# A change to a kernel

A Trainium2 kernel in raw Bass. Each change is traced through the code before it is run; then its result is given, and at the end why.

## The inputs

From the reference program:

~~~python
kernel_name = 'mk_adj_preln_d4_adj_r2_c59c73'
~~~

The reference program's inputs, by name, type and shape:

~~~text
x: float32 [64, 128, 128]
adj: int32 [64, 128, 128]
nodemask: float32 [64, 128]
L0_gnn_W: float32 [128, 128]
L0_gnn_b: float32 [128]
L0_gnn_a: float32 [256]
L1_gnn_W1: float32 [128, 128]
L1_gnn_b1: float32 [128]
L1_gnn_W2: float32 [128, 128]
L1_gnn_b2: float32 [128]
L1_gnn_Wu: float32 [128, 256]
L1_gnn_bu: float32 [128]
L2_gnn_W: float32 [128, 128]
L2_gnn_a_w: float32 [8, 256]
L2_gnn_a_b: float32 [8]
L3_gnn_W1: float32 [64, 128]
L3_gnn_b1: float32 [64]
L3_gnn_g1: float32 [64]
L3_gnn_be1: float32 [64]
L3_gnn_W2: float32 [1, 64]
L3_gnn_b2: float32 [1]
L3_gnn_Wg: float32 [128, 128]
L3_gnn_bg: float32 [128]
L3_gnn_gg: float32 [128]
L3_gnn_beg: float32 [128]
L3_gnn_Wt: float32 [128, 256]
L3_gnn_bt: float32 [128]
~~~

## The kernel

This version passes the check below. Parts that the changes do not touch are left out, as marked.

~~~python
from contextlib import ExitStack
import numpy as np
import concourse.bass as bass
from concourse import mybir
ALU = mybir.AluOpType
ACT = mybir.ActivationFunctionType
F32 = mybir.dt.float32
BF16 = mybir.dt.bfloat16
I32 = mybir.dt.int32
AX = mybir.AxisListType
B, N, C = 64, 128, 128
G = 4
QUADS = B // G
QC = G * N
# ... lines 15 to 23 left out
HID = C // 2
BIAS = 12
MAXED = (0, 2)
def done(n):
    return n + 1 + BIAS
def constants():
# ... lines 30 to 41 left out
    slab, half, step, node = np.meshgrid(MAXED, range(2), range(8), range(N), indexing="ij")
    other = (node + 1 + 8 * slab + 32 * half + step) % N
    ends = (np.arange(N)[:, None] == node.reshape(1, -1)) * 1.0 + (np.arange(N)[:, None] == other.reshape(1, -1))
# ... lines 45 to 57 left out
def build(nc, a, out):
    with ExitStack() as ctx:
        k = Parts()
        k.a = a
        k.sb = lambda c, name, shape, dt: c.enter_context(nc.sbuf_tensor(name, shape, dt))
        k.ps = lambda c, name, shape, dt=F32: c.enter_context(nc.psum_tensor(name, shape, dt))
        k.sem = lambda name: ctx.enter_context(nc.semaphore(name))
        sb = lambda name, shape, dt=F32: k.sb(ctx, name, shape, dt)
# ... lines 66 to 91 left out
        k.wgT = sb("l3_wgT", [C, C])
        k.wtT = sb("l3_wtT", [C, 2, C])
        k.bt = sb("l3_bt_bc", [N, C])
# ... lines 95 to 101 left out
def phase_load(nc, k, a):
    with ExitStack() as ctx:
# ... lines 104 to 112 left out
        ps = k.ps(ctx, "w_ps", [N, 8, 512])
        loaded, turned, copied, folded, spread = (k.sem(n) for n in (
            "w_loaded", "w_turned", "w_copied", "w_folded", "w_spread"))
        n_load = [0]
        DEPTH = 4
        ring = k.sb(ctx, "adj_ring", [N, DEPTH, QC], I32)
# ... lines 119 to 131 left out
        with nc.Block() as block:
            @block.sync
            def _(sp):
                def load(dst, src):
                    sp.dma_start(dst, src).then_inc(loaded, 16)
                    n_load[0] += 1
# ... lines 138 to 166 left out
            def _(act):
                for g in range(QUADS):
                    if g >= DEPTH:
                        act.wait_ge(masked, g - DEPTH + 1)
                        act.wait_ge(x_in[g % DEPTH], 16 * (g // DEPTH))
                    act.dma_start(ring[:, g % DEPTH, :].rearrange("n (b c) -> n b c", c=N),
                                  a["adj"][g * G:(g + 1) * G].rearrange("b n m -> n b m")).then_inc(adj_in[g % DEPTH], 16)
                    act.dma_start(k.x[:, g * QC:(g + 1) * QC].rearrange("n (b c) -> n b c", c=C),
                                  a["x"][g * G:(g + 1) * G].rearrange("b n c -> n b c")).then_inc(x_in[g % DEPTH], 16)
            @block.tensor
            def _(pe):
                pe.wait_ge(loaded, 16 * n_load[0])
                for i, (_, rows, _) in enumerate(turns):
                    last = nc.tensor.transpose(ps[:, i // 4, (i % 4) * N:(i % 4) * N + rows], raw[0:rows, i, :],
                                               k.ident[0:rows, 0:rows])
                for s in (0, 1):
                    nc.tensor.transpose(ps[:, 3, s * HEADS:(s + 1) * HEADS], a2raw[:, s * C:(s + 1) * C],
                                        k.ident[0:HEADS, 0:HEADS])
                nc.tensor.transpose(ps[:, 3, N:N + B], nmraw[:, :], k.ident[0:B, 0:B]).then_inc(turned, 1)
                pe.wait_ge(copied, 1)
                nc.tensor.matmul(ps[:, 4, 0:2], w0T[:, :], acol[:, :], start=True, stop=True)
                nc.tensor.matmul(ps[:, 5, 0:2 * HEADS], l2wT[:, :], aT[:].rearrange("c s h -> c (s h)"), start=True, stop=True)
                nc.tensor.matmul(ps[:, 6, 0:2], b0mat[:, :], acol[:, :], start=True, stop=True).then_inc(folded, 1)
# ... lines 190 to 224 left out
def phase_norm(nc, k, layer):
    with ExitStack() as ctx:
        sb = lambda name: k.sb(ctx, f"n{layer}_{name}", [N, B], F32)
        msum, mdif, squares, within, apart, ve, sd = (sb(n) for n in (
            "mean_sum", "mean_dif", "squares", "within", "apart", "var_eps", "std"))
        halves, parts, eps_added, rooted = k.norm_sems
        with nc.Block() as block:
            @block.vector
            def _(dve):
                mean = (k.stats[:, :, 1], k.stats[:, :, 4])
                summed = (k.stats[:, :, 2], k.stats[:, :, 5])
# ... lines 236 to 248 left out
            def _(act):
                act.wait_ge(eps_added, layer + 1)
                nc.scalar.activation(sd[:, :], ve[:, :], ACT.Sqrt).then_inc(rooted, 1)
# ... lines 252 to 262 left out
def phase_gat(nc, k):
    phase_norm(nc, k, 0)
    with ExitStack() as ctx:
        sb = lambda name, shape, dt=F32: k.sb(ctx, "g_" + name, shape, dt)
# ... lines 267 to 276 left out
        psT, psH, psE, psD, psO = (k.ps(ctx, "g_" + n, [N, QC]) for n in ("psT", "psH", "psE", "psD", "psO"))
        sem = lambda name: k.sem("g_" + name)
        transposed, relued, h_mm, h_ready, e_mm, e_copied, leaky, negmax, expd = (sem(n) for n in (
            "transposed", "relued", "h_mm", "h_ready", "e_mm", "e_copied", "leaky", "negmax", "expd"))
        ex_turned, exT_ready, recip, scaled, out_mm, added = (sem(n) for n in (
# ... lines 282 to 293 left out
        with nc.Block() as block:
            @block.gpsimd
            def _(pool):
                for s in (k.centered, k.normed):
                    pool.sem_inc(s, BIAS)
                def step(g, p):
                    pool.wait_ge(transposed, done(g - 2))
                    normalize(nc, k, pool, xn[:, p, :], 0, g)
                with pool.Fori(0, QUADS // 2) as t:
                    for u in (0, 1):
                        step(2 * t + u, u)
            @block.tensor
            def _(pe):
# ... lines 307 to 314 left out
                def slot(g, p, exists):
# ... lines 316 to 349 left out
            def _(act):
# ... lines 351 to 356 left out
                def slot(g, p, exists):
# ... lines 358 to 375 left out
            def _(dve):
                for s in (h_ready, leaky, negmax, exT_ready, recip, scaled, added):
                    dve.sem_inc(s, BIAS)
                def slot(g, p, exists):
# ... lines 380 to 397 left out
                    if exists(4):
# ... lines 399 to 401 left out
                        for i in range(G):
                            xs = k.x[:, bass.ds((m * G + i) * C, C)]
# ... lines 404 to 422 left out
def phase_maxpass(nc, k):
    phase_norm(nc, k, 1)
    with ExitStack() as ctx:
        sb = lambda name, shape, dt=F32: k.sb(ctx, "m_" + name, shape, dt)
# ... lines 427 to 435 left out
        both = sb("both", [C, QC])
# ... lines 437 to 440 left out
        psF, psTT, psC, psU = (k.ps(ctx, "m_" + n, [N, QC]) for n in ("psF", "psTT", "psC", "psU"))
        psS = k.ps(ctx, "m_psS", [N, 4, 512])
        sem = lambda name: k.sem("m_" + name)
# ... lines 444 to 447 left out
        selected, reduced, merged, summed, mT_ready, u_mm, added = (sem(n) for n in (
# ... lines 449 to 452 left out
        def quads(eng, quad):
            quad(0, 0, False, True)
            with eng.Fori(0, QUADS // 2 - 1) as t:
                for u in (0, 1):
                    quad(2 * t + (u + 1), 1 - u, True, True)
            quad(QUADS - 1, 1, True, False)
        with nc.Block() as block:
            @block.sync
            def _(sp):
                sp.dma_start(sel[:, :], k.a["c_sel"]).then_inc(consts, 16)
                sp.dma_start(nhot[:, :], k.a["c_nhot"]).then_inc(consts, 16)
                sp.wait_ge(consts, 32)
            @block.gpsimd
            def _(pool):
                def step(g, p):
                    pool.wait_ge(transposed, done(g - 2))
                    normalize(nc, k, pool, xn[:, p, :], 1, g)
                with pool.Fori(0, QUADS // 2) as t:
                    for u in (0, 1):
                        step(2 * t + u, u)
# ... lines 473 to 593 left out
            def _(dve):
# ... lines 595 to 631 left out
                def update(g):
                    dve.wait_ge(u_mm, done(g))
                    xs = k.x[:, bass.ds(g * QC, QC)]
# ... lines 635 to 680 left out
def phase_heads(nc, k):
    phase_norm(nc, k, 2)
    with ExitStack() as ctx:
        sb = lambda name, shape, dt=F32: k.sb(ctx, "a_" + name, shape, dt)
# ... lines 685 to 706 left out
        psF, psA, psO = (k.ps(ctx, "a_" + n, [N, QC]) for n in ("psF", "psA", "psO"))
        psE = k.ps(ctx, "a_psE", [N, 2, HC])
        sem = lambda name: k.sem("a_" + name)
        grounded, consts, cleared, transposed, relued, h_mm, h_ready, s_mm, s_split = (sem(n) for n in (
            "grounded", "consts", "cleared", "transposed", "relued", "h_mm", "h_ready", "s_mm", "s_split"))
        placed, e_mm, e_copied, leaky, negmax, expd = (sem(n) for n in (
            "placed", "e_mm", "e_copied", "leaky", "negmax", "expd"))
        recip, scaled, att_mm, att_ready, out_mm, added = (sem(n) for n in (
# ... lines 715 to 728 left out
        with nc.Block() as block:
# ... lines 730 to 747 left out
            def _(pool):
# ... lines 749 to 752 left out
                def slot(g, p, i, behind, ahead):
                    n = g * G + i
                    if behind(3):
                        at = (i - 3) % G
                        pool.wait_ge(recip, done(n - 3))
                        per_head = ex[:, at, :].rearrange("n (h j) -> n h j", j=N)
                        nc.gpsimd.tensor_tensor(per_head, per_head, rz[:, at, :].unsqueeze(2).broadcast_to([N, HEADS, N]),
                                                ALU.mult).then_inc(scaled, 1)
                    if i == 1 and ahead(2):
                        normal(g + 2, p)
# ... lines 763 to 766 left out
            def _(pe):
# ... lines 768 to 780 left out
                def hidden(g):
# ... lines 782 to 785 left out
                def slot(g, p, i, behind, ahead):
# ... lines 787 to 822 left out
            def _(act):
# ... lines 824 to 829 left out
                def hidden(g, p):
# ... lines 831 to 833 left out
                def slot(g, p, i, behind, ahead):
                    n = g * G + i
                    if behind(2):
# ... lines 837 to 841 left out
                        for h in range(HEADS):
                            last = nc.scalar.activation(ex[:, at, b(h)], eu[:, i % 2, b(h)], ACT.Exp,
                                                        bias=nmx[:, i % 2, h:h + 1], accum_out=zs[:, at, h:h + 1])
# ... lines 845 to 857 left out
            def _(dve):
# ... lines 859 to 880 left out
                def finish(g):
                    dve.wait_ge(out_mm, done(g * G + (G - 1)))
                    xs = k.x[:, bass.ds(g * QC, QC)]
# ... lines 884 to 886 left out
                def slot(g, p, i, behind, ahead):
# ... lines 888 to 900 left out
                    if behind(1):
                        m = n - 1
                        dve.wait_ge(e_copied, done(m))
                        nc.vector.scalar_tensor_tensor(out=eu[:, odd, :], in0=psE[:, odd, :], scalar=0.01, in1=eu[:, odd, :],
                                                       op0=ALU.mult, op1=ALU.add).then_inc(leaky, 1)
                        dve.wait_ge(leaky, done(m))
                        dve.wait_ge(expd, done(m - 2))
                        nc.vector.tensor_reduce(nmx[:, odd, :], eu[:, odd, :].rearrange("n (h j) -> n h j", j=N), AX.X, ALU.max,
                                                negate=True).then_inc(negmax, 1)
# ... lines 910 to 915 left out
DUP = N + HID
SLABS = 4
DS = 8
HALF = DS * N
SC = 2 * HALF
NMAX = len(MAXED)
TAIL = HALF - HID
def phase_pairs(nc, k, a, out):
    phase_norm(nc, k, 3)
    with ExitStack() as ctx:
        hd = k.sb(ctx, "hd", [C, B * DUP + N], F32)
        alpha = k.sb(ctx, "p_alpha", [N, 1], F32)
        beta = k.sb(ctx, "p_beta", [N, 1], F32)
        diag0 = k.sb(ctx, "p_diag0", [N, 2 * N], F32)
# ... lines 930 to 944 stand in the diff
        hT = k.sb(ctx, "i_hT", [C, 2, QC], F32)
        rest = k.sb(ctx, "i_rest", [N, 2, G * HID], F32)
        psT, psY = k.ps(ctx, "i_psT", [N, QC]), k.ps(ctx, "i_psY", [N, 2, QC])
        sem = lambda name: k.sem("i_" + name)
        consts, transposed, relued, copied, y_mm, high_ready, rest_ready, mid_ready, low_ready = (sem(n) for n in (
            "consts", "transposed", "relued", "copied", "y_mm", "high_ready", "rest_ready", "mid_ready", "low_ready"))
        b = lambda i: slice(i * N, (i + 1) * N)
        part = lambda g, t: split[:, bass.ds(g * (G * 3 * HID), G * 3 * HID)].rearrange("n (b t o) -> n b t o", b=G, t=3)[:, :, t, :]
        rows = lambda v: v.rearrange("n (b o) -> n b o", o=HID)
        def quads(eng, step):
            with eng.Fori(0, QUADS // 2) as t:
                for u in (0, 1):
                    step(2 * t + u, u)
        with nc.Block() as block:
            @block.sync
            def _(sp):
                sp.dma_start(ends[:, :], k.a["c_ends"]).then_inc(consts, 16)
                sp.wait_ge(consts, 16)
            @block.gpsimd
            def _(pool):
                def step(g, p):
                    pool.wait_ge(transposed, done(g - 2))
                    normalize(nc, k, pool, xn[:, p, :], 3, g)
                quads(pool, step)
            @block.tensor
            def _(pe):
                for s in (transposed, y_mm):
                    pe.sem_inc(s, BIAS)
                def step(g, p):
                    pe.wait_ge(k.normed, normalized(3, g))
                    pe.wait_ge(relued, done(g - 1))
                    for i in range(G):
                        last = nc.tensor.transpose(psT[:, b(i)], xn[:, p, b(i)], k.ident[:, :])
                    last.then_inc(transposed, 1)
                    pe.wait_ge(relued, done(g))
                    pe.wait_ge(high_ready, done(g - 2))
                    pe.wait_ge(rest_ready, done(g - 2))
                    for i in range(G):
                        last = nc.tensor.matmul(psY[:, p, i * HID:(i + 1) * HID], hT[:, p, b(i)], k.p1T[:, :], start=True, stop=True)
                    last.then_inc(y_mm, 1)
                quads(pe, step)
            @block.scalar
            def _(act):
                for s in (relued, high_ready):
                    act.sem_inc(s, BIAS)
                def step(g, p):
                    act.wait_ge(transposed, done(g))
                    act.wait_ge(y_mm, done(g - 2))
                    act.wait_ge(copied, done(g - 2))
                    nc.scalar.activation(hT[:, p, :], psT[:, :], ACT.Relu).then_inc(relued, 1)
                    act.wait_ge(y_mm, done(g))
                    nc.scalar.activation(part(g, 0), rows(psY[:, p, 0:G * HID]), ACT.Copy, scale=-1.0).then_inc(high_ready, 1)
                quads(act, step)
            @block.vector
            def _(dve):
                for s in (copied, rest_ready, mid_ready, low_ready):
                    dve.sem_inc(s, BIAS)
                nc.vector.tensor_scalar(p1T2[:, :], k.p1T[:, :], 2.0, None, ALU.mult)
                def step(g, p):
                    dve.wait_ge(relued, done(g))
                    src = hT[:, p, :].rearrange("c (b n) -> c b n", n=N)
                    dst = hd[:, bass.ds(g * (G * DUP), G * DUP)].rearrange("c (b n) -> c b n", n=DUP)
                    nc.vector.tensor_copy(dst[:, :, 0:N], src)
                    nc.vector.tensor_copy(dst[:, :, N:DUP], src[:, :, 0:HID]).then_inc(copied, 1)
                    dve.wait_ge(high_ready, done(g))
                    dve.wait_ge(low_ready, done(g - 2))
                    nc.vector.scalar_tensor_tensor(out=rows(rest[:, p, :]), in0=rows(psY[:, p, 0:G * HID]), scalar=-1.0, in1=part(g, 0),
                                                   op0=ALU.mult, op1=ALU.subtract).then_inc(rest_ready, 1)
                    dve.wait_ge(rest_ready, done(g))
                    nc.vector.tensor_copy(part(g, 1), rows(rest[:, p, :])).then_inc(mid_ready, 1)
                    dve.wait_ge(mid_ready, done(g))
                    nc.vector.tensor_tensor(part(g, 2), rows(rest[:, p, :]), part(g, 1), ALU.subtract).then_inc(low_ready, 1)
                quads(dve, step)
def windows(hd, n, s):
    one = hd[:, bass.ds(n * DUP, N)]
    far = hd[:, bass.ds(n * DUP + (1 + DS * s), N)]
# ... lines 1021 to 1030 stand in the diff
        hsq = sb("hsq", [N, B * SLABS])
        tot = sb("tot", [N, 2])
        fold = sb("fold", [N, N])
        ones = sb("ones", [N, N])
        none = sb("none", [N, HID], BF16)
        weights = sb("weights", [N, 3, 3 * HID], BF16)
# ... lines 1037 to 1041 left out
        sem = lambda name: k.sem("v_" + name)
        cleared, consts, sub_done, psub_done, vabs_done, max_done, one_ready, w_mm, evacuated, squared, totals, folded, algebra, rooted, own_mm = (sem(n) for n in (
            "cleared", "consts", "sub_done", "psub_done", "vabs_done", "max_done", "one_ready", "w_mm", "evacuated", "squared", "totals", "folded", "algebra", "rooted", "own_mm"))
        weighed = sem("weighed")
        stored = [sem(f"stored{s}") for s in range(SLABS)]
# ... lines 1047 to 1055 left out
        with nc.Block() as block:
            @block.sync
            def _(sp):
                sp.dma_start(fold[:, :], k.a["c_fold"]).then_inc(consts, 16)
                sp.wait_ge(consts, 16)
                for s in range(SLABS):
                    sp.sem_inc(stored[s], 16)
                for m in range(B * SLABS):
# ... lines 1064 to 1069 stand in the diff
            def _(pool):
                for s in (weighed, psub_done):
                    pool.sem_inc(s, BIAS)
                def step(n, u):
                    pool.wait_ge(w_mm, done(n * SLABS - (2 * SLABS + 3)))
                    nc.gpsimd.tensor_copy(weights[:, u % 3, :], split[:, bass.ds(n * (3 * HID), 3 * HID)]).then_inc(weighed, 1)
                    one, far = windows(hd, n, SLABS - 1)
                    pool.wait_ge(vabs_done, done(2 * n - 1))
                    pool.wait_ge(w_mm, done((n - 2) * SLABS + 3))
                    nc.gpsimd.tensor_tensor(D[:, home(u, SLABS - 1), :].rearrange("c (h d i) -> c h d i", h=2, i=N), one, far,
                                            ALU.subtract).then_inc(psub_done, 1)
                graphs(pool, step)
            @block.vector
            def _(dve):
                for s in (sub_done, vabs_done, max_done, one_ready):
                    dve.sem_inc(s, BIAS)
# ... lines 1086 to 1089 left out
                def ahead(n, u):
                    nc.vector.tensor_copy(psX[:, u % 2, :], hd[:, bass.ds(n * DUP, N)]).then_inc(one_ready, 1)
                def step(n, u):
                    own = psX[:, u % 2, :].unsqueeze(1).unsqueeze(1).broadcast_to([C, 2, DS, N])
                    def larger(s):
                        dve.wait_ge(w_mm, done((n - 1) * SLABS + s // 2))
                        nc.vector.tensor_tensor(slab(s), own, windows(hd, n, s)[1], ALU.max).then_inc(max_done, 1)
# ... lines 1097 to 1143 left out
            def _(act):
                for s in (evacuated, squared):
                    act.sem_inc(s, BIAS)
                def step(n, u):
                    for at, s in enumerate(ORDER):
                        m = n * SLABS + at
                        buf = (u + at) % 3
                        act.wait_ge(w_mm, done(m))
                        act.wait_ge(stored[s], 16 * n + 16)
                        nc.scalar.activation(hid[:, s, :], psW[:, buf, :], ACT.Identity,
                                             accum_out=hsum[:, bass.ds(m, 1)]).then_inc(evacuated, 1)
                        act.wait_ge(squared, done(m - 2))
                        nc.scalar.activation(junk[:, at % 2, :], psW[:, buf, :], ACT.Square,
                                             accum_out=hsq[:, bass.ds(m, 1)]).then_inc(squared, 1)
                graphs(act, step)
                act.wait_ge(algebra, 5)
                nc.scalar.activation(v[:, 5:6], v[:, 4:5], ACT.Sqrt).then_inc(rooted, 1)
            @block.tensor
            def _(pe):
# ... lines 1163 to 1165 left out
                def step(n, u):
                    pe.wait_ge(weighed, done(n))
                    for at, s in enumerate(ORDER):
# ... lines 1169 to 1185 left out
                        for c in (0, 512):
                            for half in (0, 1):
                                w = width(c, half)
                                last = nc.tensor.matmul(psW[half * HID:half * HID + HID, buf, c:c + w], product[:, :],
                                                        D[:, home(u, s), half * HALF + c:half * HALF + c + w], start=s not in MAXED, stop=True)
                        last.then_inc(w_mm, 1)
                graphs(pe, step)
                pe.wait_ge(totals, 1)
                for part in (0, 1):
                    last = nc.tensor.matmul(psS[:, part:part + 1], fold[:, :], tot[:, part:part + 1], start=True, stop=True)
# ... lines 1196 to 1206 stand in the diff
        negbeta = sb("negbeta", [N, 1])
        linrows = sb("linrows", [N, 1])
        rowbias = sb("rowbias", [N, 1])
# ... lines 1210 to 1216 stand in the diff
        rz = sb("rz", [N, 2])
        ex = sb("ex", [N, 2, N])
        dg = sb("dg", [N, 2, N])
        attT = sb("attT", [N, 2, N])
# ... lines 1221 to 1227 stand in the diff
        rows_ready, turned, rot_ready, fwd_ready, m_mm, negmax, expd = (sem(n) for n in (
            "rows_ready", "turned", "rot_ready", "fwd_ready", "m_mm", "negmax", "expd"))
# ... lines 1230 to 1236 stand in the diff
        def graphs(eng, step):
            def peeled(n):
                step(n, n % 2, n // 2, *(0 <= n - lag < B for lag in range(LAGS)))
            for n in range(8):
                peeled(n)
            with eng.Fori(0, (B - 8) // 2) as t:
                for u in (0, 1):
                    step(2 * t + (u + 8), u, t + 4, *(True for lag in range(LAGS)))
            for n in range(B, B + LAGS - 1):
                peeled(n)
        slot = lambda p, s: 2 * p + s // 2
        with nc.Block() as block:
# ... lines 1249 to 1269 stand in the diff
                        sp.wait_ge(p0_mm, done(n))
                        load(2 * n + 4)
                        sp.wait_ge(affine_done, done(2 * n + 1))
                        load(2 * n + 5)
            @block.gpsimd
            def _(pool):
                pool.dma_start(dmask[:, :], k.a["c_dmask"]).then_inc(consts, 16)
                pool.dma_start(linrows[:, :], k.a["c_linrows"]).then_inc(consts, 16)
                for p in range(4):
# ... lines 1279 to 1294 stand in the diff
                nc.vector.memset(dg[:].rearrange("r p c -> r (p c)"), 1.0)
                nc.vector.tensor_tensor(coef[:, 0:1], alpha[:, :], w2, ALU.mult)
                nc.vector.tensor_tensor(coef[:, 1:2], beta[:, :], w2, ALU.mult)
                nc.vector.tensor_scalar(negbeta[:, :], beta[:, :], -1.0, None, ALU.mult)
                nc.vector.memset(place[:].rearrange("r m c -> r (m c)"), 0.0).then_inc(cleared, 1)
                dve.wait_ge(cleared, 1)
                for m, share in ((0, 0.99), (1, 1.0)):
                    nc.vector.tensor_scalar(place[0:HID, m, m:m + 1], k.pcol[0:HID, 3:4], share, None, ALU.mult)
                    nc.vector.tensor_scalar(place[HID:N, m, 2 + m:3 + m], k.pcol[HID:N, 3:4], share, None, ALU.mult)
                nc.vector.tensor_scalar(linear[0:HID, 0:1], coef[0:HID, 0:1], 0.01, None, ALU.mult)
                nc.vector.tensor_scalar(linear[HID:N, 2:3], coef[HID:N, 0:1], 0.01, None, ALU.mult)
                nc.vector.tensor_scalar(dg[:, 0, :], dg[:, 0, :], coef[:, 1:2], None, ALU.mult).then_inc(set_up, 1)
                dve.wait_ge(consts, 32)
                dve.wait_ge(unfolded, 1)
                nc.vector.scalar_tensor_tensor(out=rowbias[:, :], in0=psA[:, 1:2], scalar=linrows[:, 0:1], in1=k.pcol[:, 4:5],
                                               op0=ALU.mult, op1=ALU.add).then_inc(set_up, 1)
# ... lines 1311 to 1317 stand in the diff
                    if zero:
                        dve.wait_ge(loaded[slot(p, 1)], 16 * t + 16)
                        dve.wait_ge(p0_mm, done(n - 1))
                        nc.vector.tensor_scalar(hid[:, 1, :], h[:, slot(p, 1), 1, :], alpha[:, 0:1], negbeta[:, 0:1],
                                                ALU.mult, ALU.max).then_inc(vrelu_done, 1)
                    if two:
                        m = n - 2
                        dve.wait_ge(turned, done(m))
                        if four:
                            dve.wait_ge(written[p], 16 * (t - 1))
                        nc.vector.tensor_tensor(
                            rot[:, p, :].rearrange("i (s q d) -> i s q d", s=4, q=4),
                            psT[:, :].rearrange("i (d q s) -> i s q d", d=4, q=4)[:, 0:4],
                            dmask[:, :].rearrange("i (s q d) -> i s q d", s=4, q=4), ALU.mult).then_inc(rot_ready, 1)
                    if six:
                        m = n - 6
                        dve.wait_ge(expd, done(m))
                        dve.wait_ge(dg_ready, done(m - 2))
                        nc.vector.reciprocal(rz[:, p:p + 1], zs[:, p:p + 1]).then_inc(recip, 1)
                        dve.wait_ge(recip, done(m))
                        dve.wait_ge(att_mm, done(m - 2))
                        nc.vector.tensor_scalar(dg[:, p, :], k.ident[:, :], rz[:, p:p + 1], None, ALU.mult).then_inc(dg_ready, 1)
                    if five:
                        m = n - 5
                        dve.wait_ge(m_mm, done(m))
                        dve.wait_ge(expd, done(m - 2))
                        nc.vector.tensor_reduce(nmx[:, q:q + 1], psM[:, 0:N], AX.X, ALU.max, negate=True).then_inc(negmax, 1)
                    if zero:
                        leaky(n, 2)
                    if seven:
                        m = n - 7
                        dve.wait_ge(y_ready, done(m))
                        nc.vector.bn_stats(ystats[:, bass.ds(m, 1), :], hy[:, bass.ds(m * C, C)]).then_inc(counted, 1)
                    if six:
                        m = n - 6
                        dve.wait_ge(att_mm, done(m))
                        dve.wait_ge(y_mm, done(m - 2))
                        nc.vector.tensor_copy(attT[:, p, :], psA[:, 0:N]).then_inc(att_ready, 1)
                    if zero:
# ... lines 1357 to 1365 stand in the diff
                for s in (arelu_done, affine_done, rows_ready, expd, hg_ready, y_ready):
                    act.sem_inc(s, BIAS)
# ... lines 1368 to 1374 stand in the diff
                    if zero:
                        act.wait_ge(loaded[slot(p, 0)], 16 * t + 16)
                        act.wait_ge(p0_mm, done(n - 1))
                        nc.scalar.activation(hid[:, 0, :], h[:, slot(p, 0), 0, :], ACT.Relu, bias=beta[:, 0:1],
                                             scale=alpha[:, 0:1]).then_inc(arelu_done, 1)
                    if one:
                        m = n - 1
                        act.wait_ge(p1_mm, done(m))
                        act.wait_ge(turned, done(m - 1))
                        nc.scalar.activation(rows[:, :], psR[:, q, :], ACT.Identity, bias=rowbias[:, 0:1]).then_inc(rows_ready, 1)
                    if zero:
                        act.wait_ge(loaded[slot(p, 2)], 16 * t + 16)
                        affine(n, p, 2)
                    if seven:
                        m = n - 7
                        act.wait_ge(y_mm, done(m))
                        nc.scalar.activation(hy[:, bass.ds(m * C, C)], psA[:, 128:256], ACT.Identity,
                                             bias=k.pcol[:, 5:6]).then_inc(y_ready, 1)
                    if zero:
                        affine(n, p, 3)
                    if five:
                        m = n - 5
                        act.wait_ge(hg_mm, done(m))
                        act.wait_ge(y_mm, done(m - 2))
                        nc.scalar.activation(hg[:, q, :], psG[:, 0:C], ACT.Copy).then_inc(hg_ready, 1)
                        act.wait_ge(negmax, done(m))
                        act.wait_ge(att_mm, done(m - 2))
                        act.wait_ge(recip, done(m - 2))
                        nc.scalar.activation(ex[:, q, :], psM[:, 0:N], ACT.Exp, bias=nmx[:, q:q + 1],
                                             accum_out=zs[:, q:q + 1]).then_inc(expd, 1)
# ... lines 1405 to 1411 stand in the diff
                pe.wait_ge(set_up, 2)
                def first(n, p):
                    pe.wait_ge(rows_ready, done(n - 2))
                    pe.wait_ge(arelu_done, done(n))
                    pe.wait_ge(vrelu_done, done(n))
                    for q in range(4):
                        nc.tensor.matmul(psR[32 * q:32 * q + 32, p, :], place[:, 0, :], hid[:, q // 2, (q % 2) * 512:(q % 2) * 512 + 512],
                                         start=True, stop=False)
                    for q in range(4):
                        last = nc.tensor.matmul(psR[32 * q:32 * q + 32, p, :], linear[:, :],
                                                h[:, slot(p, 0), q // 2, (q % 2) * 512:(q % 2) * 512 + 512], start=False, stop=False)
                    last.then_inc(p0_mm, 1)
                def second(m, p):
# ... lines 1425 to 1431 stand in the diff
                    if one:
                        second(n - 1, q)
                    if five:
                        m = n - 5
                        pe.wait_ge(fwd_ready, done(m))
                        pe.wait_ge(expd, done(m - 1))
                        nc.tensor.matmul(psM[:, 0:N], k.ident[:, :], fwd[:, q, :], start=True, stop=False)
                        nc.tensor.matmul(psM[:, 0:N], fwd[:, q, :], k.ident[:, :], start=False, stop=False)
# ... lines 1440 to 1447 stand in the diff
                        pe.wait_ge(expd, done(m))
                        pe.wait_ge(y_ready, done(m - 1))
                        nc.tensor.matmul(psA[:, 0:N], ex[:, p, :], dg[:, p, :], start=True, stop=True).then_inc(att_mm, 1)
                    if zero:
                        first(n, p)
                    if one:
                        m = n - 1
                        pe.wait_ge(rows_ready, done(m))
                        pe.wait_ge(rot_ready, done(m - 1))
                        for d in range(4):
                            last = nc.tensor.transpose(psT[:, d * N:(d + 1) * N], rows[:, d * N:(d + 1) * N], k.ident[:, :])
                        last.then_inc(turned, 1)
                    if six:
                        m = n - 6
                        pe.wait_ge(att_ready, done(m))
# ... lines 1463 to 1482 stand in the diff
                for u in (0, 1):
                    step(2 * t + u, u, t)
# ... lines 1485 to 1491 stand in the diff
                    at[0] += 1
                    ins.then_inc(algebra, 1)
                    dve.wait_ge(algebra, at[0])
                c = lambda i: v[:, i:i + 1]
                gg, beg = k.pcol[:, 6:7], k.pcol[:, 7:8]
                link(nc.vector.bn_aggr(mv[:, :], ystats[:].rearrange("c b s -> c (b s)")))
                link(nc.vector.tensor_scalar(c(0), mv[:, 1:2], EPS, None, ALU.add))
                dve.wait_ge(rooted, 1)
# ... lines 1500 to 1503 left out
                def relu(g, p):
                    dve.wait_ge(scaled, done(g))
                    nc.vector.scalar_tensor_tensor(out=yn[:, p, :], in0=yn[:, p, :], scalar=0.01, in1=yn[:, p, :],
                                                   op0=ALU.mult, op1=ALU.max).then_inc(leaky, 1)
                def step(g, p, t, next=True):
# ... lines 1509 to 1536 stand in the diff
                act.wait_ge(algebra, 2)
                nc.scalar.activation(v[:, 1:2], v[:, 0:1], ACT.Sqrt).then_inc(rooted, 1)
                act.wait_ge(algebra, 6)
                def step(g, p, t):
                    act.wait_ge(u_mm, done(g - 2))
                    nc.scalar.activation(yn[:, p, :], hy[:, bass.ds(g * QC, QC)], ACT.Identity, bias=v[:, 5:6],
                                         scale=v[:, 3:4]).then_inc(scaled, 1)
                quads(act, step)
            @block.tensor
# ... lines 1546 to 1569 stand in the diff
        'L3_gnn_bt']
def kernel(**inputs):
    import numpy as _np
    import concourse.bacc as _bacc
    from concourse import mybir as _mybir
# ... lines 1575 to 1585 left out
~~~

## The check

Each version is built for the chip and then run in the instruction-level simulator with its race detector on. The run must end, and the outputs must be finite and agree with the reference within bounds. A version can fail by a data race, a semaphore race, a deadlock, NaN or inf, wrong values, a read of memory that it has not written, or a refusal by the build. The simulator fills memory that was never written with NaN and refuses most reads of bytes that still belong to an earlier tile.

## Change 1, to the kernel above

~~~diff
--- before.py
+++ after.py
@@ -930,15 +930,17 @@
         ystats = k.sb(ctx, "y_stats", [C, B, 6], F32)
         scratch = nc.dram_tensor("pair_scores", (4, N * 2 * N), F32).ap()
         hidden = nc.dram_tensor("pair_hidden", (B * SLABS, N, HALF), F32).ap()
+        ring = k.sb(ctx, "pair_ring", [N, SLABS + 1, SC], F32)
+        loaded = [k.sem(f"s_loaded{i}") for i in range(4)]
         with ExitStack() as hctx:
             split = k.sb(hctx, "p_split", [N, B * 3 * HID], BF16)
             ends = k.sb(hctx, "p_ends", [N, NMAX * 2 * HALF], BF16)
             p1T2 = k.sb(hctx, "p_w1T2", [C, HID], F32)
             phase_pair_inputs(nc, k, hd, split, ends, p1T2)
-            phase_pair_hidden(nc, k, hd, split, ends, p1T2, hidden, alpha, beta, diag0)
+            phase_pair_hidden(nc, k, hd, split, ends, p1T2, ring, loaded, hidden, alpha, beta, diag0)
         hy = k.sb(ctx, "hy", [N, B * C], F32)
-        phase_pair_scores(nc, k, hd, hy, hidden, alpha, beta, diag0, scratch, ystats)
-        phase_output(nc, k, hd, hy, ystats, out)
+        phase_pair_scores(nc, k, hd, hy, ring, loaded, hidden, alpha, beta, diag0, scratch, ystats)
+        phase_output(nc, k, hy, ystats, out)
 def phase_pair_inputs(nc, k, hd, split, ends, p1T2):
     with ExitStack() as ctx:
         xn = k.sb(ctx, "i_xn", [N, 2, QC], F32)
@@ -1021,10 +1023,12 @@
     part = list(one.ap)[0]
     return (bass.AP(one.tensor, one.offset, [part, [0, 2], [0, DS], [1, N]]),
             bass.AP(far.tensor, far.offset, [part, [HID // 2, 2], [1, DS], [1, N]]))
-def phase_pair_hidden(nc, k, hd, split, ends, p1T2, hidden, alpha, beta, diag0):
+def load_products(sp, ring, loaded, hidden, j):
+    sp.dma_start(ring[:, j % 4, :].rearrange("p (m c) -> p m c", m=2),
+                 hidden[2 * j:2 * j + 2].rearrange("m p c -> p m c")).then_inc(loaded[j % 4], 16)
+def phase_pair_hidden(nc, k, hd, split, ends, p1T2, D, loaded, hidden, alpha, beta, diag0):
     with ExitStack() as ctx:
         sb = lambda name, shape, dt=F32: k.sb(ctx, "v_" + name, shape, dt)
-        D = sb("pairs", [C, SLABS + 1, SC])
         hid = sb("hid", [N, SLABS, HALF])
         junk = sb("junk", [N, 2, HALF], BF16)
         hsum = sb("hsum", [N, B * SLABS])
@@ -1064,6 +1068,11 @@
                     s = ORDER[m % SLABS]
                     sp.wait_ge(evacuated, done(m))
                     sp.dma_start(hidden[m // SLABS * SLABS + s], hid[:, s, :]).then_inc(stored[s], 16)
+                sp.wait_ge(w_mm, done(B * SLABS - 1))
+                for s in range(SLABS):
+                    sp.wait_ge(stored[s], 16 * B)
+                for j in range(4):
+                    load_products(sp, D, loaded, hidden, j)
                 for s in range(SLABS):
                     sp.wait_ge(stored[s], 16 * (B + 1))
             @block.gpsimd
@@ -1196,11 +1205,12 @@
                 last.then_inc(folded, 1)
                 pe.wait_ge(algebra, 13)
                 nc.tensor.matmul(psS[:, 4:5], spread[0:HID, :], ones[0:HID, 0:1], start=True, stop=True).then_inc(own_mm, 1)
-def phase_pair_scores(nc, k, hd, hy, hidden, alpha, beta, diag0, scratch, ystats):
+def phase_pair_scores(nc, k, hd, hy, ring, loaded, hidden, alpha, beta, diag0, scratch, ystats):
     with ExitStack() as ctx:
         sb = lambda name, shape, dt=F32: k.sb(ctx, "s_" + name, shape, dt)
-        h = sb("h", [N, 4, 2, HALF])
-        hid = sb("hid", [N, SLABS, HALF])
+        h = ring[:, 0:4, :].rearrange("p j (m c) -> p j m c", m=2)
+        hid = sb("hid", [N, 2, HALF])
+        affined = ring[:, 4, :].rearrange("p (s c) -> p s c", s=2)
         place = sb("place", [N, 2, 32])
         linear = sb("linear", [N, 32])
         coef = sb("coef", [N, 2])
@@ -1210,7 +1220,7 @@
         dmask = sb("dmask", [N, HID])
         rows = sb("rows", [N, 512])
         rot = sb("rot", [N, 2, HID])
-        wide = sb("wide", [N, 2, 2 * N])
+        wide = sb("wide", [N, 2, N])
         fwd = sb("fwd", [N, 2, N])
         nmx = sb("nmx", [N, 2])
         zs = sb("zs", [N, 2])
@@ -1221,7 +1231,7 @@
         hx = sb("hx", [C, 2, N])
         hg = sb("hg", [N, 2, C])
         psR = k.ps(ctx, "s_psR", [N, 2, 512])
-        psT, psM, psA, psG = (k.ps(ctx, "s_" + n, [N, 512]) for n in ("psT", "psM", "psA", "psG"))
+        psT, psM, psA, psG, psO = (k.ps(ctx, "s_" + n, [N, 512]) for n in ("psT", "psM", "psA", "psG", "psO"))
         sem = lambda name: k.sem("s_" + name)
         consts, cleared, set_up, unfolded, prefilled, arelu_done, vrelu_done, affine_done, leaky_done, p0_mm, p1_mm = (sem(n) for n in (
             "consts", "cleared", "set_up", "unfolded", "prefilled", "arelu_done", "vrelu_done", "affine_done", "leaky_done", "p0_mm", "p1_mm"))
@@ -1230,7 +1240,7 @@
         recip, dg_ready, att_mm, att_ready, hg_mm, hg_ready, y_mm, y_ready, counted = (sem(n) for n in (
             "recip", "dg_ready", "att_mm", "att_ready", "hg_mm", "hg_ready", "y_mm", "y_ready", "counted"))
         hx_ready = sem("hx_ready")
-        loaded = [sem(f"loaded{i}") for i in range(4)]
+        xb_ready, xo_mm, x_added = sem("xb_ready"), sem("xo_mm"), sem("x_added")
         written = [sem("written0"), sem("written1")]
         back = [sem("back0"), sem("back1")]
         LAGS = 8
@@ -1249,21 +1259,23 @@
             @block.sync
             def _(sp):
                 def load(j):
-                    sp.dma_start(h[:, j % 4, :, :], hidden[2 * j:2 * j + 2].rearrange("m p c -> p m c")).then_inc(loaded[j % 4], 16)
+                    load_products(sp, ring, loaded, hidden, j)
                 def scatter(m):
                     sp.wait_ge(rot_ready, done(m))
                     dst = scratch[m % 4]
                     sp.dma_start(bass.AP(dst.tensor, dst.offset + 1, [[2 * N + 1, N], [1, HID]]), rot[:, m % 2, :]).then_inc(written[m % 2], 16)
                 def gather(m):
                     sp.wait_ge(written[m % 2], 16 * (m // 2 + 1))
+                    sp.wait_ge(m_mm, done(m - 2))
+                    src = scratch[m % 4].rearrange("(i j) -> i j", j=2 * N)
+                    sp.dma_start(fwd[0:HID, m % 2, :], src[0:HID, 0:N]).then_inc(back[m % 2], 16)
                     sp.wait_ge(fwd_ready, done(m - 2))
-                    sp.dma_start(wide[:, m % 2, :], scratch[m % 4].rearrange("(i j) -> i j", j=2 * N)).then_inc(back[m % 2], 16)
-                for j in range(4):
-                    load(j)
-                sp.wait_ge(prefilled, 64)
+                    sp.dma_start(wide[HID:N, m % 2, :], src[HID:N, HID:HID + N]).then_inc(back[m % 2], 16)
                 for n in range(B + 3):
                     if n >= 3:
                         gather(n - 3)
+                    if n == 2:
+                        sp.wait_ge(prefilled, 64)
                     if 2 <= n < B + 2:
                         scatter(n - 2)
                     if n + 2 < B:
@@ -1279,16 +1291,19 @@
                     pool.dma_start(scratch[p].rearrange("(i j) -> i j", j=2 * N), diag0[:, :]).then_inc(prefilled, 16)
                 pool.wait_ge(consts, 32)
                 pool.wait_ge(prefilled, 64)
-                pool.sem_inc(hx_ready, BIAS)
+                for s in (hx_ready, xb_ready):
+                    pool.sem_inc(s, BIAS)
                 def step(n, p, t, zero, one, two, three, four, five, six, seven):
                     if four:
                         m = n - 4
-                        pool.wait_ge(hg_mm, done(m - 2))
+                        pool.wait_ge(xo_mm, done(m - 2))
                         nc.gpsimd.tensor_copy(hx[:, p, :], hd[:, bass.ds(m * DUP, N)]).then_inc(hx_ready, 1)
+                        xs = k.x[:, bass.ds(m * C, C)]
+                        nc.gpsimd.tensor_tensor(xs, xs, k.bt[:, :], ALU.add).then_inc(xb_ready, 1)
                 graphs(pool, step)
             @block.vector
             def _(dve):
-                for s in (vrelu_done, leaky_done, rot_ready, fwd_ready, negmax, recip, dg_ready, att_ready, counted):
+                for s in (vrelu_done, leaky_done, rot_ready, fwd_ready, negmax, recip, dg_ready, att_ready, counted, x_added):
                     dve.sem_inc(s, BIAS)
                 w2 = k.pcol[:, 3:4]
                 nc.vector.memset(linear[:, :], 0.0)
@@ -1311,7 +1326,7 @@
                 dve.wait_ge(set_up, 2)
                 def leaky(m, s):
                     dve.wait_ge(affine_done, done(2 * m + (s - 2)))
-                    nc.vector.scalar_tensor_tensor(out=hid[:, s, :], in0=hid[:, s, :], scalar=0.01, in1=hid[:, s, :],
+                    nc.vector.scalar_tensor_tensor(out=affined[:, s - 2, :], in0=affined[:, s - 2, :], scalar=0.01, in1=affined[:, s - 2, :],
                                                    op0=ALU.mult, op1=ALU.max).then_inc(leaky_done, 1)
                 def step(n, p, t, zero, one, two, three, four, five, six, seven):
                     q = 1 - p
@@ -1357,9 +1372,16 @@
                         leaky(n, 3)
                     if four:
                         m = n - 4
-                        dve.wait_ge(back[p], 16 * (t - 1))
+                        dve.wait_ge(back[p], 32 * (t - 1))
                         dve.wait_ge(m_mm, done(m - 2))
-                        nc.vector.tensor_tensor(fwd[:, p, :], wide[:, p, 0:N], wide[:, p, N:2 * N], ALU.add).then_inc(fwd_ready, 1)
+                        nc.vector.tensor_copy(fwd[HID:N, p, 0:HID], wide[HID:N, p, HID:N])
+                        nc.vector.tensor_copy(fwd[HID:N, p, HID:N], wide[HID:N, p, 0:HID]).then_inc(fwd_ready, 1)
+                    if five:
+                        m = n - 5
+                        dve.wait_ge(xo_mm, done(m))
+                        dve.wait_ge(xb_ready, done(m))
+                        xs = k.x[:, bass.ds(m * C, C)]
+                        nc.vector.tensor_tensor(xs, psO[:, 0:C], xs, ALU.add).then_inc(x_added, 1)
                 graphs(dve, step)
             @block.scalar
             def _(act):
@@ -1368,7 +1390,7 @@
                 act.wait_ge(set_up, 2)
                 def affine(n, p, s):
                     act.wait_ge(p1_mm, done(n - 1))
-                    nc.scalar.activation(hid[:, s, :], h[:, slot(p, s), s % 2, :], ACT.Identity, bias=beta[:, 0:1],
+                    nc.scalar.activation(affined[:, s - 2, :], h[:, slot(p, s), s % 2, :], ACT.Identity, bias=beta[:, 0:1],
                                          scale=alpha[:, 0:1]).then_inc(affine_done, 1)
                 def step(n, p, t, zero, one, two, three, four, five, six, seven):
                     q = 1 - p
@@ -1405,7 +1427,7 @@
                 graphs(act, step)
             @block.tensor
             def _(pe):
-                for s in (p0_mm, p1_mm, turned, m_mm, att_mm, hg_mm, y_mm):
+                for s in (p0_mm, p1_mm, turned, m_mm, att_mm, hg_mm, xo_mm, y_mm):
                     pe.sem_inc(s, BIAS)
                 pe.wait_ge(set_up, 1)
                 nc.tensor.matmul(psA[:, 1:2], dg[0:HID, 0, :], dg[0:HID, 1, 0:1], start=True, stop=True).then_inc(unfolded, 1)
@@ -1425,7 +1447,7 @@
                     pe.wait_ge(leaky_done, done(2 * m + 1))
                     for q in range(4):
                         last = nc.tensor.matmul(psR[32 * q:32 * q + 32, p, :], place[:, 1, :],
-                                                hid[:, 2 + q // 2, (q % 2) * 512:(q % 2) * 512 + 512], start=False, stop=True)
+                                                affined[:, q // 2, (q % 2) * 512:(q % 2) * 512 + 512], start=False, stop=True)
                     last.then_inc(p1_mm, 1)
                 def step(n, p, t, zero, one, two, three, four, five, six, seven):
                     q = 1 - p
@@ -1440,8 +1462,10 @@
                         nc.tensor.matmul(psM[:, 0:N], k.identb[:, :], k.negm[:, bass.ds(m * N, N)], start=False,
                                          stop=True).then_inc(m_mm, 1)
                         pe.wait_ge(hg_ready, done(m - 1))
+                        pe.wait_ge(x_added, done(m - 1))
                         pe.wait_ge(hx_ready, done(m))
                         nc.tensor.matmul(psG[:, 0:C], hx[:, q, :], k.wgT[:, :], start=True, stop=True).then_inc(hg_mm, 1)
+                        nc.tensor.matmul(psO[:, 0:C], hx[:, q, :], k.wtT[:, 0, :], start=True, stop=True).then_inc(xo_mm, 1)
                     if six:
                         m = n - 6
                         pe.wait_ge(dg_ready, done(m))
@@ -1463,20 +1487,16 @@
                         pe.wait_ge(hg_ready, done(m))
                         nc.tensor.matmul(psA[:, 128:256], hg[:, p, :], attT[:, p, :], start=True, stop=True).then_inc(y_mm, 1)
                 graphs(pe, step)
-def phase_output(nc, k, hd, hy, ystats, out):
+def phase_output(nc, k, hy, ystats, out):
     with ExitStack() as ctx:
         sb = lambda name, shape, dt=F32: k.sb(ctx, "o_" + name, shape, dt)
         mv = sb("mv", [C, 2])
         v = sb("v", [C, 6])
-        hq = sb("hq", [C, 2, QC])
         yn = sb("yn", [C, 2, QC])
-        t1 = sb("t1", [N, 2, QC])
-        res = sb("res", [N, 2, QC])
         psU = k.ps(ctx, "o_psU", [N, 2, 512])
         sem = lambda name: k.sem("o_" + name)
-        algebra, rooted, scaled, leaky, h_copied, u_mm, biased, res_ready = (sem(n) for n in (
-            "algebra", "rooted", "scaled", "leaky", "h_copied", "u_mm", "biased", "res_ready"))
-        stored = [sem("stored0"), sem("stored1")]
+        algebra, rooted, scaled, leaky, u_mm, summed, stored = (sem(n) for n in (
+            "algebra", "rooted", "scaled", "leaky", "u_mm", "summed", "stored"))
         b = lambda i: slice(i * N, (i + 1) * N)
         def quads(eng, step):
             with eng.Fori(0, QUADS // 2) as t:
@@ -1485,7 +1505,7 @@
         with nc.Block() as block:
             @block.vector
             def _(dve):
-                for s in (leaky, biased, res_ready):
+                for s in (leaky, summed):
                     dve.sem_inc(s, BIAS)
                 at = [0]
                 def link(ins):
@@ -1509,28 +1529,14 @@
                     if next:
                         relu(g + 1, 1 - p)
                     dve.wait_ge(u_mm, done(g))
-                    dve.wait_ge(res_ready, done(g - 2))
-                    nc.vector.tensor_tensor(
-                        t1[:, p, :].rearrange("n (b c) -> n b c", c=C), psU[:, p, :].rearrange("n (b c) -> n b c", c=C),
-                        k.bt[:, :].unsqueeze(1).broadcast_to([N, G, C]), ALU.add).then_inc(biased, 1)
-                    dve.wait_ge(biased, done(g))
-                    dve.wait_ge(stored[p], 16 * t + 16)
-                    nc.vector.tensor_tensor(res[:, p, :], t1[:, p, :], k.x[:, bass.ds(g * QC, QC)], ALU.add).then_inc(res_ready, 1)
+                    xs = k.x[:, bass.ds(g * QC, QC)]
+                    nc.vector.tensor_tensor(xs, psU[:, p, :], xs, ALU.add).then_inc(summed, 1)
                 relu(0, 0)
                 with dve.Fori(0, QUADS // 2 - 1) as t:
                     for u in (0, 1):
                         step(2 * t + u, u, t)
                 step(QUADS - 2, 0, QUADS // 2 - 1)
                 step(QUADS - 1, 1, QUADS // 2 - 1, next=False)
-            @block.gpsimd
-            def _(pool):
-                pool.sem_inc(h_copied, BIAS)
-                def step(g, p, t):
-                    pool.wait_ge(u_mm, done(g - 2))
-                    nc.gpsimd.tensor_copy(
-                        hq[:, p, :].rearrange("c (b n) -> c b n", n=N),
-                        hd[:, bass.ds(g * (G * DUP), G * DUP)].rearrange("c (b n) -> c b n", n=DUP)[:, :, 0:N]).then_inc(h_copied, 1)
-                quads(pool, step)
             @block.scalar
             def _(act):
                 act.sem_inc(scaled, BIAS)
@@ -1546,24 +1552,19 @@
             def _(pe):
                 pe.sem_inc(u_mm, BIAS)
                 def step(g, p, t):
-                    pe.wait_ge(h_copied, done(g))
                     pe.wait_ge(leaky, done(g))
-                    pe.wait_ge(biased, done(g - 2))
+                    pe.wait_ge(summed, done(g - 2))
                     for i in range(G):
-                        nc.tensor.matmul(psU[:, p, b(i)], hq[:, p, b(i)], k.wtT[:, 0, :], start=True, stop=False)
-                        last = nc.tensor.matmul(psU[:, p, b(i)], yn[:, p, b(i)], k.wtT[:, 1, :], start=False, stop=True)
+                        last = nc.tensor.matmul(psU[:, p, b(i)], yn[:, p, b(i)], k.wtT[:, 1, :], start=True, stop=True)
                     last.then_inc(u_mm, 1)
                 quads(pe, step)
             @block.sync
             def _(sp):
-                for p in (0, 1):
-                    sp.sem_inc(stored[p], 16)
                 for g in range(QUADS):
-                    sp.wait_ge(res_ready, done(g))
+                    sp.wait_ge(summed, done(g))
                     sp.dma_start(out[g * G:(g + 1) * G].rearrange("b n c -> n b c"),
-                                 res[:, g % 2, :].rearrange("n (b c) -> n b c", c=C)).then_inc(stored[g % 2], 16)
-                for p in (0, 1):
-                    sp.wait_ge(stored[p], 16 * (QUADS // 2) + 16)
+                                 k.x[:, g * QC:(g + 1) * QC].rearrange("n (b c) -> n b c", c=C)).then_inc(stored, 16)
+                sp.wait_ge(stored, 16 * QUADS)
 _INS = ['x', 'adj', 'nodemask', 'L0_gnn_W', 'L0_gnn_b', 'L0_gnn_a', 'L1_gnn_W1', 'L1_gnn_b1', 'L1_gnn_W2', 'L1_gnn_b2',
         'L1_gnn_Wu', 'L1_gnn_bu', 'L2_gnn_W', 'L2_gnn_a_w', 'L2_gnn_a_b', 'L3_gnn_W1', 'L3_gnn_b1', 'L3_gnn_g1',
         'L3_gnn_be1', 'L3_gnn_W2', 'L3_gnn_b2', 'L3_gnn_Wg', 'L3_gnn_bg', 'L3_gnn_gg', 'L3_gnn_beg', 'L3_gnn_Wt',
~~~

### Trace

1. Hunks in order.
- `phase_pairs`: new SBUF `ring` [N, 5, 2048] fp32 and four `loaded` semaphores, shared by the hidden and scores phases.
- `load_products` is added; `D` becomes `ring`.
- Hidden-phase SP: waits on `w_mm` and `stored`, then four loads from `hidden` into `D[:, 0:4]`.
- Scores: `h` is `ring[:, 0:4]`, `affined` is `ring[:, 4]`, `hid` shrinks to 2 slabs, `wide` to N columns.
- New bank `psO`; new semaphores `xb_ready`, `xo_mm`, `x_added`.
- `gather` becomes two DMAs on `back[m % 2]`; the `prefilled` wait moves to n == 2.
- Pool adds `bt` into `k.x`.
- DVE: `back` wait is 32-based, two copies into `fwd`, `psO` added into `k.x`.
- ACT and PE use `affined`; PE gains the `psO` matmul.
- Output: `hq`, `t1`, `res` and the Pool block go; sums land in `k.x`; one `stored`.

2. Do the moved loads overwrite `D` while it is in use? SP waits `sp.wait_ge(w_mm, done(B * SLABS - 1))` = 255 + 1 + 12 = 268, the last product group, and PE is the last printed reader of `D`. Its writers feed those matmuls through waits in left-out lines. The `w_mm` wait covers the ring.

3. Do the moved loads read `hidden` after it has landed? They read `hidden[2j:2j+2]` for j = 0..3, rows 0 to 7: graphs 0 and 1, all four slabs. Each `stored[s]` starts at 16 (`sp.sem_inc(stored[s], 16)`) and gains 16 per store, B = 64 stores per slab, final value 16·65 = 1040. The new wait is `sp.wait_ge(stored[s], 16 * B)` = 1024: the seed plus 63 stores' worth. The suspicion: one store per slab may be in flight, and the count could be filled by a later store while an early one is unfinished.

4. Testing that. Store n of slab s is issued after `evacuated >= done(m)`, and that evacuation is issued after `act.wait_ge(stored[s], 16 * n + 16)`. For n = 0 the wait is 16, the seed. For n = 1 it is 32, met only by store 0, as store 1 cannot yet be issued. For n = 63 it is 1024, stores 0..62. So one store per semaphore is in flight at a time, the arrangement the Trainium skill, "DMA: Bandwidth & Descriptors", asks for. The value 1024 means stores 0..62 complete; SP already knows this through `evacuated` at m = 252..255. Store 63 writes rows 252..255 and reads `hid`, disjoint from rows 0..7 and from `ring`. The trailing wait of 1040 remains. The suspicion closes on ACT's `stored` wait.

5. The four loads cross the block boundary in flight. Readers wait `loaded[slot(p, 1)] >= 16 * t + 16`: n = 0 gives slot 0 at 16; n = 1 gives slot 2 at 16; n = 2, t = 1 gives slot 0 at 32, from `load(4)` issued after `p0_mm >= done(0)`. n = 63: t = 31, value 512, 32 loads per slot. The semaphores are created once and shared, so the counts carry over. `ring` outlives `hctx`, so no freed bytes are targeted. `affined` is slot 4, never loaded, written by `affine` before `leaky` and `second` read it, under the old `affine_done`, `leaky_done`, `p1_mm` waits.

6. Space. `ring` is 40 KiB and replaces `D` (40 KiB) in the hidden phase, and `h` (32 KiB) plus half of `hid` (8 KiB) in scores; `wide` shrinks 1 KiB. It is now also live in the inputs phase (+40 KiB), whose own tiles are 4 + 4 + 2 KiB against the hidden phase's larger set. In output it replaces 16 KiB of removed tiles, while the scores tiles are freed. PSUM in scores: 2 + 5 = 7 of 8 banks.

7. `gather` values. Scatter puts row i, d = 0..63, at column i + 1 + d of a 256-wide row. For i < 64 the highest column is 127, so `src[0:HID, 0:N]` holds everything, and the old second addend, columns 128..255, is only `diag0` prefill. For i ≥ 64 the columns run 65..191; `src[HID:N, HID:HID + N]` spans 64..191. `wide[.., HID:N]` is source 128..191, going to `fwd` columns 0..63; `wide[.., 0:HID]` is source 64..127, going to 64..127, diagonal included. This equals the old sum provided the dropped parts of `diag0` are zero; the lines that write `diag0` are left out. Only partitions 64..127 of `wide` are written and read.

8. `gather` ordering. The DMA into `fwd[0:HID, m % 2]` follows `m_mm >= done(m - 2)`, the previous reader of that slot; the DMA into `wide` follows `fwd_ready >= done(m - 2)`, attached to the second DVE copy. DVE waits `back[p] >= 32 * (t - 1)`: n = 4, m = 0, t = 2 gives 32; n = 5 gives `back[1]` 32; n = 67, m = 63, t = 33 gives 1024 = 32 gathers × 32. Both DMAs must be complete. Gather m + 2 waits on `m_mm done(m)`, which follows `fwd_ready done(m)`, so no later increment fills the count. The `rot` wait `written[p]` is unchanged.

9. A cycle? SP trip n needs `m_mm done(n - 5)`, made at PE step n, which needs `fwd_ready(n - 5)` from DVE step n − 1, which needs gather n − 5 from SP trip n − 2. PE step n needs loads from trip n − 2 only. `gather(0)` at n = 3 and `scatter(0)` at n = 2 both follow `prefilled >= 64`.

10. `psO` chain. PE step n, m = n − 5, waits `x_added done(m - 1)`, made at the end of DVE step n − 1 after `xo_mm done(m - 1)` from PE step n − 1. For m = 0, done(−1) = 12, the seed; all three new semaphores are seeded. DVE step n needs `xo_mm(m)` after an `att_mm` wait that PE meets later in step n without needing `x_added(m)`. Pool reuses `hx` slot p after `xo_mm done(m - 2)`; matmuls complete in program order per the Trainium skill, "TensorE: Matmul & The Clock Gate", so the `psG` read is covered too. Pool's add on `k.x` slice m precedes DVE's by `xb_ready`; slices differ between graphs. The DVE add has one PSUM input; Pool touches SBUF only.

11. Output. `out[n, c'] = x + bt + hx·wtT[0] + yn·wtT[1]`, the old sum regrouped; `hx` is the same `hd` slice as `hq`. Each `start=True` matmul writes its own 128 columns with no accumulation. `psU[:, p]` is rewritten after `summed done(g - 2)`. The removed waits guarded only `hq`, `t1`, `res`. Each `k.x` quad is written once and stored after `summed done(g)`. Sixteen stores share `stored`, with one wait at the total 256.

12. Weighing. No certain fault is found. The riskiest new access is the early read of `hidden` rows 0..7 under `stored[s] >= 1024`, closed by `act.wait_ge(stored[s], 16 * n + 16)`, which serialises the stores. Remaining exposure: the unseen `diag0` contents and space. The forecast is a pass.

Verdict before the run: it passes the check (chance of passing: 77 in 100).

### Result

The version passed the check.

## Why change 1 passed

A near version failed with a data race:

~~~text
PsumBankConflict: PSUM bank conflict (core 0): DVE READ(s_psG) and the earlier Activation READ(s_psG) both use PSUM bank 5, partitions 0-31, and nothing orders them: the earlier instruction is Activation instruction #1629 and engine DVE is only synchronized with Activation instructions through #1628.
Prior Instruction I-9527 : ACT Activation wait:S[s_y_mm]>=11 out=[dt.float32@s_hg_set:[[256, 128], [1, 128]]] in=[dt.float32@s_psG_set:[[512, 128], [1, 128]], 0, 1, 0] func=ActivationFunctionType.Copy  update:S[s_hg_ready]++1
[cut]
~~~

From that version to this one:

~~~diff
--- before.py
+++ after.py
@@ -1232,5 +1232,5 @@
         hg = sb("hg", [N, 2, C])
         psR = k.ps(ctx, "s_psR", [N, 2, 512])
-        psT, psM, psA, psG = (k.ps(ctx, "s_" + n, [N, 512]) for n in ("psT", "psM", "psA", "psG"))
+        psT, psM, psA, psG, psO = (k.ps(ctx, "s_" + n, [N, 512]) for n in ("psT", "psM", "psA", "psG", "psO"))
         sem = lambda name: k.sem("s_" + name)
         consts, cleared, set_up, unfolded, prefilled, arelu_done, vrelu_done, affine_done, leaky_done, p0_mm, p1_mm = (sem(n) for n in (
@@ -1241,5 +1241,5 @@
             "recip", "dg_ready", "att_mm", "att_ready", "hg_mm", "hg_ready", "y_mm", "y_ready", "counted"))
         hx_ready = sem("hx_ready")
-        xb_ready, x_added = sem("xb_ready"), sem("x_added")
+        xb_ready, xo_mm, x_added = sem("xb_ready"), sem("xo_mm"), sem("x_added")
         written = [sem("written0"), sem("written1")]
         back = [sem("back0"), sem("back1")]
@@ -1297,5 +1297,5 @@
                     if four:
                         m = n - 4
-                        pool.wait_ge(hg_mm, done(m - 2))
+                        pool.wait_ge(xo_mm, done(m - 2))
                         nc.gpsimd.tensor_copy(hx[:, p, :], hd[:, bass.ds(m * DUP, N)]).then_inc(hx_ready, 1)
                         xs = k.x[:, bass.ds(m * C, C)]
@@ -1379,8 +1379,8 @@
                     if five:
                         m = n - 5
-                        dve.wait_ge(hg_mm, done(m))
+                        dve.wait_ge(xo_mm, done(m))
                         dve.wait_ge(xb_ready, done(m))
                         xs = k.x[:, bass.ds(m * C, C)]
-                        nc.vector.tensor_tensor(xs, psG[:, C:2 * C], xs, ALU.add).then_inc(x_added, 1)
+                        nc.vector.tensor_tensor(xs, psO[:, 0:C], xs, ALU.add).then_inc(x_added, 1)
                 graphs(dve, step)
             @block.scalar
@@ -1428,5 +1428,5 @@
             @block.tensor
             def _(pe):
-                for s in (p0_mm, p1_mm, turned, m_mm, att_mm, hg_mm, y_mm):
+                for s in (p0_mm, p1_mm, turned, m_mm, att_mm, hg_mm, xo_mm, y_mm):
                     pe.sem_inc(s, BIAS)
                 pe.wait_ge(set_up, 1)
@@ -1465,6 +1465,6 @@
                         pe.wait_ge(x_added, done(m - 1))
                         pe.wait_ge(hx_ready, done(m))
-                        nc.tensor.matmul(psG[:, 0:C], hx[:, q, :], k.wgT[:, :], start=True, stop=True)
-                        nc.tensor.matmul(psG[:, C:2 * C], hx[:, q, :], k.wtT[:, 0, :], start=True, stop=True).then_inc(hg_mm, 1)
+                        nc.tensor.matmul(psG[:, 0:C], hx[:, q, :], k.wgT[:, :], start=True, stop=True).then_inc(hg_mm, 1)
+                        nc.tensor.matmul(psO[:, 0:C], hx[:, q, :], k.wtT[:, 0, :], start=True, stop=True).then_inc(xo_mm, 1)
                     if six:
                         m = n - 6
~~~

The place most open to failure was the new product `hx·wtT[0]`, which DVE adds into `k.x` in the same step in which ACT copies `psG[:, 0:C]` into `hg`. The rule comes from the Trainium skill, "PSUM — Partial Sum Buffer": two engines may not access one bank × quadrant at once, even two reads of disjoint columns. The message agrees with it.

The near version wrote the product to `psG[:, C:2 * C]`. ACT and DVE were both released by `hg_mm` at `done(m)`, and no wait ordered one after the other. The message names that pair: ACT's Copy I-9527, which updates `s_hg_ready`, and a DVE read of `s_psG`, in bank 5, partitions 0-31. The only DVE read of `psG` in that diff is the add.

This version gives the product its own tile, `psO` [N, 512] fp32, one whole 2 KiB bank, the seventh of eight. `psG` is then read by ACT alone, as before the change. `psO` alternates between PE and DVE: `dve.wait_ge(xo_mm, done(m))` orders the read after the write, and `pe.wait_ge(x_added, done(m - 1))` orders the next write after the read. `pool.wait_ge(xo_mm, done(m - 2))` keeps the `hx` slot until its last matmul reader ends. The chip: not run.

The trace in hindsight. Step 10 decided it: it closed the `psO` chain through `xo_mm` and `x_added`, with step 6 counting 7 of 8 banks. It never stated that a separate bank is what keeps DVE's add apart from ACT's read of `psG`, and step 12 ranked the early `hidden` read as riskiest instead. One figure is false: step 6 counts 16 KiB of removed output tiles, but `hq`, `t1` and `res` are 4 KiB each, 12 KiB in all; the version fits all the same. Step 7 rested on the left-out `diag0` lines, step 2 on left-out waits for the writers of `D`, and step 6 on tile sizes partly left out. The result settles these in the simulator: everything fits, no race on `ring` was reported, and the outputs, which depend on `fwd`, agree with the reference within bounds.

To carry over. When a change adds a matmul result that a second engine evacuates, check which PSUM bank it lands in: if ACT and DVE read one bank × quadrant, even at disjoint columns, order the two reads, for example by a wait, or move the new result to another bank or quadrant, as here to its own bank with waits in both directions against PE.
